# A change to a kernel

A Trainium2 kernel in raw Bass. Each change is traced through the code before it is run; then its result is given, and at the end why.

## The inputs

From the reference program:

~~~python
kernel_name = 'mk_adj_preln_d2_adj_r2_a1f990'
_drawn_inputs = setup_inputs
def setup_inputs(seed: int=0):
    np.random.seed(seed)
    _w = jnp.asarray
    def _rec_inputs():
        import jax
        import jax.numpy as jnp
        _gk = jax.random.key(seed)
        x = -0.0005207 + 1.001 * jax.random.normal(jax.random.fold_in(_gk, 1), (4096, 128), jnp.float32)
        _a = jax.random.bernoulli(jax.random.fold_in(_gk, 2), 0.00195312, (4096, 4096))
        _a = jnp.logical_or(_a, jnp.eye(4096, dtype=bool))
        _af = _a.astype(jnp.float32)
        adj = _af
        return (x, adj)
    x, adj = _rec_inputs()
    def _L0_gnn_setup():
        import jax, jax.numpy as jnp
        import numpy as np
        N = 4096
        D_IN = 128
        D_OUT = 128
        key = jax.random.key(seed)
        k_x, k_a, k_w, k_bias = jax.random.split(key, 4)
        x = jax.random.normal(k_x, (N, D_IN), dtype=jnp.float32)
        A_shape = jax.random.randint(k_a, (N, N), 0, 2).astype(jnp.float32)
        A_shape = A_shape.at[jnp.arange(N), jnp.arange(N)].set(1.0)
        lim = 1.0 / np.sqrt(D_IN)
        W = jax.random.uniform(k_w, (D_OUT, D_IN), jnp.float32, -lim, lim)
        bias = jax.random.uniform(k_bias, (D_OUT,), jnp.float32, -lim, lim)
        b = jnp.ones((1,), dtype=jnp.float32)
        return {'x': x, 'A_shape': A_shape, 'W': W, 'bias': bias, 'b': b}
    _L0_gnn_all = _L0_gnn_setup()
    _L0_gnn_in = {k: v for k, v in _L0_gnn_all.items() if k in ('W', 'bias', 'b')}
    del _L0_gnn_all
    def _L1_gnn_setup():
        import jax, jax.numpy as jnp
        import numpy as np
        EPS = 1e-08
        NEG = -10000000000.0
        def _l2norm(v):
            n = jnp.sqrt(jnp.sum(v * v, axis=-1, keepdims=True))
            return v / jnp.maximum(n, EPS)
        key = jax.random.key(seed)
        k1, k2, k3 = jax.random.split(key, 3)
        N, M, D = (4096, 4096, 128)
        x = jax.random.normal(k1, (N, D), dtype=jnp.float32)
        y = jax.random.normal(k2, (M, D), dtype=jnp.float32)
        adj = (jax.random.uniform(k3, (N, M)) < 0.02).astype(jnp.float32)
        adj = adj.at[jnp.arange(N), jnp.arange(N) % M].set(1.0)
        return {'x': x, 'y': y, 'adj': adj}
    _L1_gnn_all = _L1_gnn_setup()
    _L1_gnn_in = {k: v for k, v in _L1_gnn_all.items() if k in ('y',)}
    del _L1_gnn_all
    return {'x': x, 'adj': adj, 'L0_gnn_W': _L0_gnn_in['W'], 'L0_gnn_bias': _L0_gnn_in['bias'], 'L0_gnn_b': _L0_gnn_in['b'], 'L1_gnn_y': _L1_gnn_in['y']}
def setup_inputs(seed=0):
    import zlib
    import numpy as np
    out = dict(_drawn_inputs(seed))
    spreads = {}
    factors = {}
    for name, (base, spread) in spreads.items():
        noise = np.random.default_rng([zlib.crc32(name.encode()), seed]).standard_normal(out[name].shape)
        drawn = base * np.exp(spread * noise) if base else spread * noise
        out[name] = jnp.asarray(drawn.astype(out[name].dtype))
    for name, factor in factors.items():
        out[name] = (out[name] * factor).astype(out[name].dtype)
    return out
~~~

## The kernel

This version passes the check below. Parts that the changes do not touch are left out, as marked.

~~~python
from contextlib import ExitStack
import concourse.bass as bass
from concourse import mybir
F32 = mybir.dt.float32
F16 = mybir.dt.float16
BF16 = mybir.dt.bfloat16
ALU = mybir.AluOpType
ACT = mybir.ActivationFunctionType
P = 128
LN_EPS = 1e-5
NORM_EPS = 1e-8
UNIT = 64.0
VALUE = 16.0
COS = 1.0 / (UNIT * UNIT)
LOG_SHIFT = 11 * 0.6931471805599453
def two_layers(nc, x, adj, W, bias, b, y, out):
    N, D = x.shape
    NT = N // P
    SUB = 4
    BLK = SUB * P
    NB = N // BLK
# ... lines 22 to 28 stand in the diff
    with ExitStack() as ctx:
        def sb(name, shape, dt):
            return ctx.enter_context(nc.sbuf_tensor(name, shape, dt))
        def ps(name, shape, dt):
            return ctx.enter_context(nc.psum_tensor(name, shape, dt))
        def sem(name):
            return ctx.enter_context(nc.semaphore(name))
        keys_hi = [sb(f"keys_hi{l}", [P, N], F16) for l in range(2)]
# ... lines 37 to 43 stand in the diff
        q_next = sb("q_next", [P, 2, BLK], F16)
        q_now = sb("q_now", [P, 2, BLK], F16)
        half_h = sb("half_h", [P, SUB, D], F32)
        base = sb("base", [P, SUB, D], F32)
        raw = [sb(f"raw{l}", [P, SUB, D + 1], F32) for l in range(2)]
        x_res = sb("x_res", [P, SUB, D], F32)
# ... lines 50 to 56 stand in the diff
        rstd = sb("rstd", [P, SUB], F32)
# ... lines 58 to 72 stand in the diff
        b_col = sb("b_col", [P, 1], F32)
# ... lines 74 to 96 stand in the diff
                return
            eng.wait_ge(s_[name], value)
        adj_blocks = adj.rearrange("(s u p) j -> s p u j", u=SUB, p=P)
        x_blocks = x.rearrange("(s u p) d -> s p u d", u=SUB, p=P)
        y_blocks = y.rearrange("(s u p) d -> s p u d", u=SUB, p=P)
        out_blocks = out.rearrange("(s u p) d -> s p u d", u=SUB, p=P)
        def block_of(dram, s):
            return dram[bass.ds(s, 1)].rearrange("s p u d -> (s p) u d") if not isinstance(s, int) else dram[s]
# ... lines 105 to 112 left out
        def pairs(eng, step):
            for kk in range(UNROLL):
                step(0, kk, True)
            with eng.Fori(1, ITERS) as it:
                for kk in range(UNROLL):
                    step(it, kk, False)
# ... lines 119 to 124 stand in the diff
        @block.sync
        def _(sp):
            sp.dma_start(w_in[:, :], W).then_inc(s_["const_loaded"], 16)
            sp.dma_start(bias_row[:, :], bias.rearrange("(a d) -> a d", a=1).to_broadcast((P, D))).then_inc(
# ... lines 129 to 196 stand in the diff
                for jj in range(2):
                    cols = bass.ds((2 * k + jj) * P, P)
                    k_hi, k_lo = keys_hi[layer][:, cols], keys_lo[layer][:, cols]
                    if layer == 0:
                        q_hi = keys_hi[0][:, bass.ds(s * BLK, BLK)]
                        q_lo = keys_lo[0][:, bass.ds(s * BLK, BLK)]
                    else:
                        q = q_next if isinstance(s, int) and s == NB - 1 else q_now
                        q_hi, q_lo = q[:, 0, :], q[:, 1, :]
                    o = dst[:, jj * BLK:(jj + 1) * BLK]
                    nc.tensor.matmul(o, k_hi, q_hi, start=True, stop=False)
# ... lines 208 to 224 stand in the diff
                if first:
                    wait(pe, "o_free", 2 * p)
                pe.wait_ge(s_["lo_ready"], G + 1)
                hi = wts[slot][:, :].bitcast(BF16).rearrange("p (c two) -> p two c", two=2)
                for u in range(SUB):
                    o = O[:, u // 2, (u % 2) * (D + 1):(u % 2 + 1) * (D + 1)]
                    for jj in range(2):
                        c0 = jj * BLK + u * P
# ... lines 233 to 242 left out
                        last = nc.tensor.matmul(o, w_lo, v[:, 0:D + 1], start=False, stop=final and jj == 1,
                                                skip_group_check=True)
                    if final and u == 1:
                        last.then_inc(s_["o_half"], 1)
# ... lines 247 to 268 stand in the diff
                    elif before is not None:
                        products(before, p - 1, G - LAG, PAIRS - LAG + kk, UNROLL - LAG + kk)
                pairs(pe, step)
                if before == 0:
                    turn_queries(block_before(layer, s, before))
            phases(pe, run)
            for kk in range(LAG):
                products(1, 2 * NB - 1, 2 * NB * PAIRS - LAG + kk, PAIRS - LAG + kk, UNROLL - LAG + kk)
# ... lines 277 to 304 stand in the diff
                    if half == 0:
                        act.wait_ge(s_["o_half"], p + 1)
                    else:
                        act.wait_ge(s_["pv_done"], PAIRS * (p + 1))
                    nc.scalar.activation(raw[layer][:, 2 * half:2 * half + 2, :],
                                         O[:, half, 0:2 * (D + 1)].rearrange("p (u c) -> p u c", u=2),
                                         ACT.Copy).then_inc(s_["o_free"], 1)
            def run(layer, s, p, before):
# ... lines 313 to 324 stand in the diff
                    if layer == 0:
                        nc.scalar.activation(e, S[kk % 2][:, :], ACT.Tanh, scale=tanh_scale[:, 0:1]).then_inc(
                            s_["scores_free"], 1)
                        act.wait_ge(s_["scores_free"], G + 1)
                        nc.scalar.activation(e, e, ACT.Exp, scale=8.0, bias=shift_col[:, 0:1]).then_inc(
                            s_["exp_ready"], 1)
                    else:
                        nc.scalar.activation(e, S[kk % 2][:, :], ACT.Exp, scale=COS).then_inc(
# ... lines 333 to 410 stand in the diff
                dve.wait_ge(s_["inv_sum_ready"], n + 1)
                dve.wait_ge(s_["xres_ready"], n + 1)
                wait(dve, "base_ready", n)
                for u in range(SUB):
                    last = nc.vector.scalar_tensor_tensor(out=x1[:, u, :], in0=raw[0][:, u, 0:D],
                                                          scalar=inv_sum[0][:, u:u + 1], in1=x_res[:, u, :],
                                                          op0=ALU.mult, op1=ALU.add)
                last.then_inc(s_["x1_ready"], 1)
                dve.wait_ge(s_["x1_ready"], n + 1)
# ... lines 420 to 426 left out
            def hidden_b(n):
                dve.wait_ge(s_["rstd_ready"], n + 1)
                for u in range(SUB):
                    last = nc.vector.tensor_scalar(h1[:, u, :], x1[:, u, :], mv[:, u, 0:1], rstd[:, u:u + 1],
                                                   ALU.subtract, ALU.mult)
                last.then_inc(s_["hpre_ready"], 1)
                dve.wait_ge(s_["hpre_ready"], n + 1)
# ... lines 434 to 440 stand in the diff
                dve.wait_ge(s_["ss_sum_ready"], n + 1)
                nc.vector.tensor_scalar(ss[:, :], ss[:, :], NORM_EPS ** 2 * COS, None, ALU.max).then_inc(
                    s_["ss_ready"], 1)
            def finish(n, p):
                dve.wait_ge(s_["o_free"], 2 * (p + 1))
                nc.vector.reciprocal(inv_sum[1][:, :], raw[1][:, :, D]).then_inc(s_["inv_out_ready"], 1)
                dve.wait_ge(s_["inv_out_ready"], n + 1)
                nc.vector.tensor_scalar(inv_sum[1][:, :], inv_sum[1][:, :], 0.5, None, ALU.mult).then_inc(
                    s_["inv_half_ready"], 1)
                dve.wait_ge(s_["inv_half_ready"], n + 1)
                dve.wait_ge(s_["base_ready"], n + 1)
                wait(dve, "stored", 16 * n)
# ... lines 453 to 456 left out
                last.then_inc(s_["res_ready"], 1)
            def run(layer, s, p, before):
                def step(it, kk, once):
                    k = UNROLL * it + kk
# ... lines 461 to 467 stand in the diff
                    hidden = once and before == 0
                    if hidden and kk == LAG + 1:
                        dve.wait_ge(s_["stats_ready"], block_before(layer, s, before) + 1)
                    w = wts[kk][:, :]
                    nc.vector.tensor_tensor(w.rearrange("p (t i) -> p t i", t=2),
                                            expo[kk % 2][:, :].rearrange("p (t i) -> p t i", t=2),
                                            mask_pair(s, k), ALU.mult).then_inc(s_["wts_ready"], 1)
                    if hidden and kk == LAG + 1:
                        hidden_stats(block_before(layer, s, before))
                    dve.wait_ge(s_["wts_ready"], G + 1)
                    hi = w.bitcast(BF16).rearrange("p (c two) -> p two c", two=2)[:, 1, :]
                    nc.vector.tensor_tensor(wts_lo[kk][:, :], w, hi, ALU.subtract).then_inc(s_["lo_ready"], 1)
                    if once and before is not None:
                        n = block_before(layer, s, before)
                        if before == 0 and kk == LAG:
                            hidden_a(n, p - 1)
                        if before == 0 and kk == LAG + 1:
# ... lines 485 to 490 stand in the diff
                    nc.vector.tensor_tensor(q_next[:, 1, :], TQ[:, :], q_next[:, 0, :],
                                            ALU.subtract).then_inc(s_["q_ready"], 1)
            phases(dve, run)
            finish(NB - 1, 2 * NB - 1)
# ... lines 495 to 501 stand in the diff
            nc.gpsimd.memset(value_col[:, :], VALUE)
            nc.gpsimd.memset(shift_col[:, :], LOG_SHIFT)
            for l in range(2):
# ... lines 505 to 552 stand in the diff
                    last = nc.gpsimd.tensor_tensor(x_res[:, u, :], x_res[:, u, :], bias_row[:, :], ALU.add)
                last.then_inc(s_["xres_ready"], 1)
            def hidden(n):
                pool.wait_ge(s_["mv_ready"], n + 1)
                nc.gpsimd.tensor_tensor(rstd[:, :], mv[:, :, 1], eps_col[:, :], ALU.add).then_inc(
                    s_["var_ready"], 1)
                pool.wait_ge(s_["var_ready"], n + 1)
                nc.gpsimd.tensor_tensor(rstd[:, :], rstd[:, :], neg_half[:, :], ALU.pow).then_inc(
                    s_["rstd_ready"], 1)
                pool.wait_ge(s_["ss_ready"], n + 1)
                nc.gpsimd.tensor_tensor(inv[:, :], ss[:, :], neg_half[:, :], ALU.pow).then_inc(s_["inv_ready"], 1)
                wait(pool, "q_T", n)
                pool.wait_ge(s_["inv_ready"], n + 1)
                nc.gpsimd.tensor_tensor(hn1[:, :, :], h1[:, :, :], inv[:, :].to_broadcast((P, SUB, D)),
                                        ALU.mult).then_inc(s_["hn_ready"], 1)
                nc.gpsimd.tensor_tensor(half_h[:, :, :], h1[:, :, :], pos_half[:, 0:1].to_broadcast((P, SUB, D)),
                                        ALU.mult).then_inc(s_["half_ready"], 1)
            def residual_out(n):
                wait(pool, "res_ready", n)
                pool.wait_ge(s_["half_ready"], n + 1)
                nc.gpsimd.tensor_tensor(base[:, :, :], half_h[:, :, :], x1[:, :, :], ALU.add).then_inc(
                    s_["base_ready"], 1)
            def move(n, scores_done):
                wait(pool, "scores_ready", scores_done)
                pool.wait_ge(s_["q_ready"], n + 1)
                residual_out(n)
                nc.gpsimd.tensor_copy(q_now[:, :, :].rearrange("p a i -> p (a i)").bitcast(F32),
# ... lines 580 to 591 stand in the diff
_INS = ['x', 'adj', 'L0_gnn_W', 'L0_gnn_bias', 'L0_gnn_b', 'L1_gnn_y']
# ... lines 593 to 610 left out
~~~

## The check

Each version is built for the chip and then run in the instruction-level simulator with its race detector on. The run must end, and the outputs must be finite and agree with the reference within bounds. A version can fail by a data race, a semaphore race, a deadlock, NaN or inf, wrong values, a read of memory that it has not written, or a refusal by the build. The simulator fills memory that was never written with NaN and refuses most reads of bytes that still belong to an earlier tile.

## Change 1, to the kernel above

~~~diff
--- before.py
+++ after.py
@@ -22,7 +22,8 @@
     PAIRS = NT // 2
     UNROLL = 4
     ITERS = PAIRS // UNROLL
-    CHUNK = 4 * P
+    QUARTER = N // ITERS
+    QT = QUARTER // P
     VCOL = 2 * D + 2
     LAG = 2
     assert D == P and PAIRS % UNROLL == 0
@@ -37,7 +38,7 @@
         keys_lo = [sb(f"keys_lo{l}", [P, N], F16) for l in range(2)]
         vals = [sb(f"vals{l}", [P, NT, VCOL], F16) for l in range(2)]
         mask = sb("mask", [P, 2, NT, BLK], BF16)
-        adj_in = [sb(f"adj_in{i}", [P, SUB, CHUNK], F32) for i in range(2)]
+        adj_in = [sb(f"adj_in{i}", [P, SUB, QUARTER], BF16) for i in range(2)]
         expo = [sb(f"expo{i}", [P, 2 * BLK], F32) for i in range(2)]
         wts = [sb(f"wts{i}", [P, 2 * BLK], F32) for i in range(UNROLL)]
         wts_lo = [sb(f"wts_lo{i}", [P, 2 * BLK], F16) for i in range(UNROLL)]
@@ -50,7 +51,6 @@
         x1 = sb("x1", [P, SUB, D], F32)
         h1 = sb("h1", [P, SUB, D], F32)
         hn1 = sb("hn1", [P, SUB, D], F32)
-        sq = sb("sq", [P, SUB, D], F32)
         res = sb("res", [P, SUB, D], F32)
         stats = sb("stats", [P, SUB, 6], F32)
         mv = sb("mv", [P, SUB, 2], F32)
@@ -58,15 +58,21 @@
         ss = sb("ss", [P, SUB], F32)
         inv = sb("inv", [P, SUB], F32)
         inv_sum = [sb(f"inv_sum{l}", [P, SUB], F32) for l in range(2)]
-        xg = [wts[g][:, 0:BLK].rearrange("p (u d) -> p u d", u=SUB) for g in range(2)]
-        yg = [wts[g][:, BLK:2 * BLK].rearrange("p (u d) -> p u d", u=SUB) for g in range(2)]
-        hg = [wts[2 + g][:, 0:BLK].rearrange("p (u d) -> p u d", u=SUB) for g in range(2)]
-        yng = [wts[2 + g][:, BLK:2 * BLK].rearrange("p (u d) -> p u d", u=SUB) for g in range(2)]
-        hT = [expo[g][:, 0:BLK] for g in range(2)]
-        vg = [expo[g][:, BLK:2 * BLK].rearrange("p (u d) -> p u d", u=SUB) for g in range(2)]
-        stats_g = [sb(f"stats_g{g}", [P, SUB, 6], F32) for g in range(2)]
-        mv_g = [sb(f"mv_g{g}", [P, SUB, 2], F32) for g in range(2)]
-        col_g = [sb(f"col_g{g}", [P, 6, SUB], F32) for g in range(2)]
+        RING = 4
+        hg = [wts[g // 2][:, g % 2 * BLK:(g % 2 + 1) * BLK].rearrange("p (u d) -> p u d", u=SUB)
+              for g in range(NB)]
+        hng = [wts_lo[g][:, :].bitcast(F32).rearrange("p (u d) -> p u d", u=SUB) for g in range(RING)]
+        hT = [expo[g // 2][:, g % 2 * BLK:(g % 2 + 1) * BLK] for g in range(RING)]
+        stats_g = [sb(f"stats_g{g}", [P, SUB, 6], F32) for g in range(NB)]
+        mv_g = [sb(f"mv_g{g}", [P, SUB, 2], F32) for g in range(NB)]
+        rstd_g = sb("rstd_g", [P, NB, SUB], F32)
+        ss_g = sb("ss_g", [P, NB, SUB], F32)
+        inv_g = sb("inv_g", [P, NB, SUB], F32)
+        y_in = sb("y_in", [P, SUB, D], F32)
+        y_big = res
+        y_unit = sb("y_unit", [P, SUB, D], F32)
+        ssy = sb("ssy", [P, SUB], F32)
+        invy = sb("invy", [P, SUB], F32)
         w_in = sb("w_in", [P, D], F32)
         w_T = sb("w_T", [P, D], F32)
         bias_row = sb("bias_row", [P, D], F32)
@@ -74,23 +80,25 @@
         tanh_scale = sb("tanh_scale", [P, 1], F32)
         shift_col = sb("shift_col", [P, 1], F32)
         ident = sb("ident", [P, P], F32)
-        ident_b = sb("ident_b", [P, P], BF16)
         neg_half = sb("neg_half", [P, SUB], F32)
         pos_half = sb("pos_half", [P, SUB], F32)
         eps_col = sb("eps_col", [P, SUB], F32)
         value_col = sb("value_col", [P, 1], F32)
         S = [ps(f"S{i}", [P, 2 * BLK], F32) for i in range(2)]
         O = ps("O", [P, 2, 512], F32)
-        AT = ps("AT", [P, 2 * BLK], BF16)
+        TV = ps("TV", [P, BLK], F32)
         TQ = ps("TQ", [P, BLK], F32)
+        hnT_ps = [S[0][:, 0:BLK], S[0][:, BLK:2 * BLK]]
+        hT_ps = [S[1][:, 0:BLK], S[1][:, BLK:2 * BLK]]
+        v_ps = [TV[:, :], O[:, 0, :]]
         names = """const_loaded zeros_ready idents_ready scale_ready wT_ready w_ready
-            x_loaded0 x_loaded1 y_loaded0 y_loaded1 g_stats g_mv g_var g_rstd g_pre g_h g_ss g_inv g_norm g_ssy_sum g_ssy g_invy
-            g_unit g_T g_hi g_lo g_hT g_v g_vs g_vhi_x g_vhi_y g_vlo
-            adj_loaded0 adj_loaded1 at_ready mask_ready scores_ready scores_free exp_ready
+            g_stats g_mv g_var g_rstd g_pre g_h g_ss g_inv g_unit g_T g_hi g_lo g_hT g_v g_vhi g_vlo
+            y_loaded y_ss y_ss_max y_inv y_unit_ready y_T y_hi y_lo y_vhi y_vlo
+            adj_loaded0 adj_loaded1 mask_ready scores_ready scores_free exp_ready
             wts_ready lo_ready pv_done o_half o_free
             xres_loaded xres_ready inv_sum_ready x1_ready stats_ready mv_ready var_ready rstd_ready hpre_ready
             h_ready ss_sum_ready ss_ready inv_ready hn_ready half_ready base_ready q_T q_hi q_ready moved
-            inv_out_ready inv_half_ready res_ready stored""".split()
+            inv_out_ready inv_half_ready res_ready stored""".split() + [f"x_loaded{g}" for g in range(NB)]
         s_ = {n: sem(n) for n in names}
         def wait(eng, name, value):
             if isinstance(value, int) and value <= 0:
@@ -119,6 +127,8 @@
         def mask_pair(s, k):
             first = (s % 2) * NT + 2 * k
             return mask[:, :, :, :].rearrange("p a t i -> p (a t) i")[:, bass.ds(first, 2), :]
+        def with_y(p):
+            return isinstance(p, int) and p < 2
         def block_before(layer, s, before):
             return {(0, 0): s - 1, (1, 0): s + 1, (0, 1): s - 2, (1, 1): s - 1}[(layer, before)]
         block = ctx.enter_context(nc.Block())
@@ -129,68 +139,66 @@
                 s_["const_loaded"], 16)
             sp.dma_start(b_col[:, :], b.rearrange("(a d) -> a d", a=1).to_broadcast((P, 1))).then_inc(
                 s_["const_loaded"], 16)
-            def load_group(g, i):
-                if not isinstance(g, int):
-                    sp.wait_ge(s_["g_vlo"], 2 * (g - 1))
-                sp.dma_start(xg[i], block_of(x_blocks, g)).then_inc(s_[f"x_loaded{i}"], 16)
-                sp.dma_start(yg[i], block_of(y_blocks, g)).then_inc(s_[f"y_loaded{i}"], 16)
-            def load_chunk(s, c):
-                n = (NT // 4) * s + c
-                if not (isinstance(n, int) and n < 2):
-                    sp.wait_ge(s_["at_ready"], 2 * n - 2)
-                sp.dma_start(adj_in[c % 2][:, :, :],
-                             block_of(adj_blocks, s)[:, :, c * CHUNK:(c + 1) * CHUNK]).then_inc(
-                    s_[f"adj_loaded{c % 2}"], 16)
-            def load_rows(s):
-                for c in range(NT // 4):
-                    load_chunk(s, c)
-                sp.wait_ge(s_["x1_ready"], s)
-                sp.dma_start(x_res[:, :, :], block_of(x_blocks, s)).then_inc(s_["xres_loaded"], 16)
-            def store(s):
-                sp.wait_ge(s_["res_ready"], s + 1)
-                sp.dma_start(block_of(out_blocks, s), res[:, :, :]).then_inc(s_["stored"], 16)
-            load_group(0, 0)
-            load_group(1, 1)
-            load_chunk(0, 0)
-            load_chunk(0, 1)
-            with sp.Fori(1, NB // 2) as g:
-                load_group(2 * g, 0)
-                load_group(2 * g + 1, 1)
-            for c in range(2, NT // 4):
-                load_chunk(0, c)
+            for g in range(NB):
+                sp.dma_start(hg[g], x_blocks[g]).then_inc(s_[f"x_loaded{g}"], 16)
             sp.dma_start(x_res[:, :, :], x_blocks[0]).then_inc(s_["xres_loaded"], 16)
-            load_rows(1)
-            load_rows(2)
-            with sp.Fori(3, NB) as s:
-                store(s - 3)
-                load_rows(s)
-            for s in range(NB - 3, NB):
-                store(s)
-            sp.wait_ge(s_["stored"], 16 * NB)
+            def load_y(g):
+                wait(sp, "y_unit_ready", g)
+                sp.dma_start(y_in[:, :, :], block_of(y_blocks, g)).then_inc(s_["y_loaded"], 16)
+            def turn_adj(s, quarters):
+                for q in quarters:
+                    if not isinstance(s, int):
+                        sp.wait_ge(s_["wts_ready"], PAIRS * (2 * s - 2) + UNROLL * (q + 1))
+                    wait(sp, "mask_ready", 16 * SUB * (ITERS * s + q))
+                    sp.wait_ge(s_[f"adj_loaded{q % 2}"], 16 * (ITERS // 2 * s + q // 2 + 1))
+                    for u in range(SUB):
+                        sp.dma_start_transpose(
+                            mask[:, :, :, :].rearrange("p a t i -> p (a t) i")[
+                                :, bass.ds((s % 2) * NT + q * QT, QT), u * P:(u + 1) * P],
+                            adj_in[q % 2][:, u, :]).then_inc(s_["mask_ready"], 16)
+            load_y(0)
+            turn_adj(0, range(ITERS))
+            for q in range(ITERS):
+                turn_adj(1, [q])
+                load_y(q + 1)
+            for g in range(ITERS + 1, NB):
+                load_y(g)
+            with sp.Fori(2, NB) as s:
+                turn_adj(s, range(ITERS))
         @block.tensor
         def _(pe):
             pe.wait_ge(s_["idents_ready"], 1)
             pe.wait_ge(s_["const_loaded"], 48)
             nc.tensor.transpose(TQ[:, 0:P], w_in[:, :], ident[:, :]).then_inc(s_["wT_ready"], 1)
-            with pe.Fori(0, NB // 2) as g2:
-                for i in range(2):
-                    g = 2 * g2 + i
-                    pe.wait_ge(s_["g_unit"], 1 + g)
-                    for u in range(SUB):
-                        nc.tensor.transpose(S[i][:, u * P:(u + 1) * P], hg[i][:, u, :], ident[:, :])
-                    for u in range(SUB):
-                        last = nc.tensor.transpose(S[i][:, BLK + u * P:BLK + (u + 1) * P], yng[i][:, u, :],
-                                                   ident[:, :])
-                    last.then_inc(s_["g_T"], 1)
-                for i in range(2):
-                    g = 2 * g2 + i
-                    pe.wait_ge(s_["g_hT"], 1 + g)
-                    if i == 0:
-                        pe.wait_ge(s_["w_ready"], 1)
-                    for u in range(SUB):
-                        last = nc.tensor.matmul(O[:, i, u * P:(u + 1) * P], hT[i][:, u * P:(u + 1) * P],
-                                                w_T[:, :], start=True, stop=True)
-                    last.then_inc(s_["g_v"], 1)
+            def start_turn(g):
+                pe.wait_ge(s_["g_unit"], 1 + g)
+                wait(pe, "g_hi", g - 1)
+                wait(pe, "g_lo", g - 1)
+                for u in range(SUB):
+                    nc.tensor.transpose(hnT_ps[g % 2][:, u * P:(u + 1) * P], hng[g % RING][:, u, :], ident[:, :])
+                for u in range(SUB):
+                    last = nc.tensor.transpose(hT_ps[g % 2][:, u * P:(u + 1) * P], hg[g][:, u, :], ident[:, :])
+                last.then_inc(s_["g_T"], 1)
+            def start_values(g):
+                pe.wait_ge(s_["g_hT"], 1 + g)
+                if g == 0:
+                    pe.wait_ge(s_["w_ready"], 1)
+                wait(pe, "g_vlo", g - 1)
+                for u in range(SUB):
+                    last = nc.tensor.matmul(v_ps[g % 2][:, u * P:(u + 1) * P], hT[g % RING][:, u * P:(u + 1) * P],
+                                            w_T[:, :], start=True, stop=True)
+                last.then_inc(s_["g_v"], 1)
+            for t in range(NB + 1):
+                if t < NB:
+                    start_turn(t)
+                if t >= 1:
+                    start_values(t - 1)
+            def turn_y(g):
+                pe.wait_ge(s_["y_unit_ready"], g + 1)
+                wait(pe, "y_lo", g)
+                for u in range(SUB):
+                    last = nc.tensor.transpose(TQ[:, u * P:(u + 1) * P], y_unit[:, u, :], ident[:, :])
+                last.then_inc(s_["y_T"], 1)
             def scores(layer, s, G, k, kk):
                 wait(pe, "scores_free", G - 1)
                 dst = S[kk % 2]
@@ -208,17 +216,6 @@
                     nc.tensor.matmul(o, k_hi, q_lo, start=False, stop=False)
                     last = nc.tensor.matmul(o, k_lo, q_hi, start=False, stop=True)
                 last.then_inc(s_["scores_ready"], 1)
-            def turn_adj(s, it, kk):
-                if kk % 2 == 0:
-                    pe.wait_ge(s_[f"adj_loaded{kk // 2}"], 16 * (ITERS * s + it + 1))
-                wait(pe, "mask_ready", PAIRS * s + UNROLL * it + kk)
-                src = adj_in[(kk // 2) % 2][:, :, :].bitcast(BF16).rearrange("p u (j two) -> p u two j", two=2)
-                for jj in range(2):
-                    for u in range(SUB):
-                        c0 = (2 * (kk % 2) + jj) * P
-                        last = nc.tensor.transpose(AT[:, (jj * SUB + u) * P:(jj * SUB + u + 1) * P],
-                                                   src[:, u, 1, c0:c0 + P], ident_b[:, :])
-                last.then_inc(s_["at_ready"], 1)
             def products(layer, p, G, k, slot):
                 first = isinstance(k, int) and k == 0
                 final = isinstance(k, int) and k == PAIRS - 1
@@ -247,22 +244,25 @@
                 last.then_inc(s_["pv_done"], 1)
             def turn_queries(n):
                 pe.wait_ge(s_["hn_ready"], n + 1)
+                pe.wait_ge(s_["y_lo"], NB)
                 wait(pe, "q_ready", n)
                 for u in range(SUB):
                     last = nc.tensor.transpose(TQ[:, u * P:(u + 1) * P], hn1[:, u, :], ident[:, :])
                 last.then_inc(s_["q_T"], 1)
             def run(layer, s, p, before):
                 if before is None:
-                    pe.wait_ge(s_["g_vlo"], 2 * NB)
+                    pe.wait_ge(s_["g_vlo"], NB)
                 if layer == 1 and isinstance(s, int) and s == NB - 1:
                     pe.wait_ge(s_["q_ready"], s + 1)
                 elif layer == 1:
                     pe.wait_ge(s_["moved"], s + 1)
+                if isinstance(p, int) and p == 2:
+                    pe.wait_ge(s_["y_vlo"], NB)
                 def step(it, kk, once):
                     k = UNROLL * it + kk
                     G = PAIRS * p + k
-                    if layer == 0:
-                        turn_adj(s, it, kk)
+                    if with_y(p) and kk == UNROLL - 1:
+                        turn_y(ITERS * p + it)
                     scores(layer, s, G, k, kk)
                     if not once or kk >= LAG:
                         products(layer, p, G - LAG, k - LAG, (kk - LAG) % UNROLL)
@@ -277,28 +277,44 @@
         @block.scalar
         def _(act):
             act.wait_ge(s_["wT_ready"], 1)
-            nc.scalar.activation(w_T[:, :], TQ[:, 0:P], ACT.Copy).then_inc(s_["w_ready"], 1)
-            with act.Fori(0, NB // 2) as g2:
-                for i in range(2):
-                    g = 2 * g2 + i
-                    act.wait_ge(s_["g_T"], 1 + g)
-                    cols = bass.ds(g * BLK, BLK)
-                    nc.scalar.activation(hT[i], S[i][:, 0:BLK], ACT.Copy).then_inc(s_["g_hT"], 1)
-                    nc.scalar.activation(keys_hi[0][:, cols], S[i][:, 0:BLK], ACT.Copy).then_inc(s_["g_hi"], 1)
-                    nc.scalar.activation(keys_hi[1][:, cols], S[i][:, BLK:2 * BLK], ACT.Copy).then_inc(
-                        s_["g_hi"], 1)
-                for i in range(2):
-                    g = 2 * g2 + i
-                    act.wait_ge(s_["g_v"], 1 + g)
-                    for u in range(SUB):
-                        last = nc.scalar.activation(vg[i][:, u, :], O[:, i, u * P:(u + 1) * P], ACT.Copy,
-                                                    scale=col_g[i][:, 3, u:u + 1])
-                    last.then_inc(s_["g_vs"], 1)
-                    for u in range(SUB):
-                        last = nc.scalar.activation(vals[0][:, bass.ds(g * SUB + u, 1), 0:D].rearrange("p a d -> p (a d)"),
-                                                    O[:, i, u * P:(u + 1) * P], ACT.Copy,
-                                                    scale=col_g[i][:, 3, u:u + 1])
-                    last.then_inc(s_["g_vhi_x"], 1)
+            nc.scalar.activation(w_T[:, :], TQ[:, 0:P], ACT.Copy, scale=VALUE).then_inc(s_["w_ready"], 1)
+            def start_h(g):
+                act.wait_ge(s_["g_pre"], g + 1)
+                nc.scalar.activation(hg[g], hg[g], ACT.Relu).then_inc(s_["g_h"], 1)
+                act.wait_ge(s_["g_h"], g + 1)
+                wait(act, "g_T", g - RING + 1)
+                for u in range(SUB):
+                    last = nc.scalar.activation(hng[g % RING][:, u, :], hg[g][:, u, :], ACT.Square,
+                                                scale=1.0 / UNIT, accum_out=ss_g[:, g, u:u + 1])
+                last.then_inc(s_["g_ss"], 1)
+            def start_keys(g):
+                act.wait_ge(s_["g_T"], g + 1)
+                wait(act, "g_v", g - RING + 1)
+                nc.scalar.activation(hT[g % RING], hT_ps[g % 2], ACT.Copy).then_inc(s_["g_hT"], 1)
+                nc.scalar.activation(keys_hi[0][:, g * BLK:(g + 1) * BLK], hnT_ps[g % 2], ACT.Copy).then_inc(
+                    s_["g_hi"], 1)
+            def start_values(g):
+                act.wait_ge(s_["g_v"], g + 1)
+                nc.scalar.activation(vals[0][:, g * SUB:(g + 1) * SUB, 0:D],
+                                     v_ps[g % 2].rearrange("p (u d) -> p u d", u=SUB), ACT.Copy).then_inc(
+                    s_["g_vhi"], 1)
+            for t in range(NB + 2):
+                if t < NB:
+                    start_h(t)
+                if 1 <= t <= NB:
+                    start_keys(t - 1)
+                if t >= 2:
+                    start_values(t - 2)
+            def y_squares(g):
+                act.wait_ge(s_["y_loaded"], 16 * (g + 1))
+                wait(act, "y_T", g)
+                for u in range(SUB):
+                    last = nc.scalar.activation(y_unit[:, u, :], y_in[:, u, :], ACT.Square, scale=1.0 / UNIT,
+                                                accum_out=ssy[:, u:u + 1])
+                last.then_inc(s_["y_ss"], 1)
+            def store(n):
+                act.wait_ge(s_["res_ready"], n + 1)
+                act.dma_start(block_of(out_blocks, n), res[:, :, :]).then_inc(s_["stored"], 16)
             def evacuate(layer, n, p):
                 wait(act, "x1_ready" if layer == 0 else "res_ready", n)
                 for half in range(2):
@@ -313,12 +329,8 @@
                 def step(it, kk, once):
                     k = UNROLL * it + kk
                     G = PAIRS * p + k
-                    if layer == 0:
-                        act.wait_ge(s_["at_ready"], PAIRS * s + k + 1)
-                        if not isinstance(s, int):
-                            act.wait_ge(s_["wts_ready"], PAIRS * (p - 1) + k + 1)
-                        nc.scalar.activation(mask_pair(s, k), AT[:, :].rearrange("p (t i) -> p t i", t=2),
-                                             ACT.Copy).then_inc(s_["mask_ready"], 1)
+                    if with_y(p) and kk == 0:
+                        y_squares(ITERS * p + it)
                     act.wait_ge(s_["scores_ready"], G + 1)
                     wait(act, "wts_ready", G - 1)
                     e = expo[kk % 2][:, :]
@@ -333,78 +345,78 @@
                             s_["scores_free"], 1)
                     if once and kk == LAG - 1 and before is not None:
                         evacuate(before, block_before(layer, s, before), p - 1)
+                    if with_y(p) and kk == UNROLL - 1:
+                        g = ITERS * p + it
+                        act.wait_ge(s_["y_T"], g + 1)
+                        nc.scalar.activation(keys_hi[1][:, bass.ds(g * BLK, BLK)], TQ[:, :], ACT.Copy).then_inc(
+                            s_["y_hi"], 1)
                 pairs(act, step)
                 if before == 0:
                     n = block_before(layer, s, before)
                     act.wait_ge(s_["q_T"], n + 1)
                     wait(act, "moved", n)
                     nc.scalar.activation(q_next[:, 0, :], TQ[:, :], ACT.Copy).then_inc(s_["q_hi"], 1)
-            act.wait_ge(s_["g_vhi_x"], NB)
-            act.wait_ge(s_["g_vlo"], 2 * NB)
+                if layer == 0 and not (isinstance(s, int) and s == 0):
+                    act.wait_ge(s_["x1_ready"], s)
+                    act.dma_start(x_res[:, :, :], block_of(x_blocks, s)).then_inc(s_["xres_loaded"], 16)
+                if before == 1:
+                    store(block_before(layer, s, before))
+            act.wait_ge(s_["g_vlo"], NB)
             act.wait_ge(s_["scale_ready"], 1)
             phases(act, run)
             evacuate(1, NB - 1, 2 * NB - 1)
+            store(NB - 1)
+            act.wait_ge(s_["stored"], 16 * NB)
         @block.vector
         def _(dve):
-            with dve.Fori(0, NB // 2) as g2:
-                for i in range(2):
-                    g = 2 * g2 + i
-                    dve.wait_ge(s_[f"x_loaded{i}"], 16 * (1 + g2))
-                    for u in range(SUB):
-                        last = nc.vector.bn_stats(stats_g[i][:, u, :], xg[i][:, u, :])
-                    last.then_inc(s_["g_stats"], 1)
-                for i in range(2):
-                    g = 2 * g2 + i
-                    dve.wait_ge(s_["g_stats"], g + 1)
-                    dve.wait_ge(s_[f"y_loaded{i}"], 16 * (1 + g2))
-                    for u in range(SUB):
-                        last = nc.vector.tensor_tensor_reduce(out=yng[i][:, u, :], in0=yg[i][:, u, :],
-                                                              in1=yg[i][:, u, :], scale=COS, scalar=0.0,
-                                                              op0=ALU.mult, op1=ALU.add,
-                                                              accum_out=col_g[i][:, 4, u:u + 1])
-                    last.then_inc(s_["g_ssy_sum"], 1)
-                    for u in range(SUB):
-                        last = nc.vector.bn_aggr(mv_g[i][:, u, :], stats_g[i][:, u, :])
-                    last.then_inc(s_["g_mv"], 1)
-                for i in range(2):
-                    dve.wait_ge(s_["g_ssy_sum"], 2 * g2 + i + 1)
-                    nc.vector.tensor_scalar(col_g[i][:, 4, :], col_g[i][:, 4, :], NORM_EPS ** 2 * COS, None,
-                                            ALU.max).then_inc(s_["g_ssy"], 1)
-                for i in range(2):
-                    g = 2 * g2 + i
-                    dve.wait_ge(s_["g_rstd"], 1 + g)
-                    for u in range(SUB):
-                        last = nc.vector.tensor_scalar(hg[i][:, u, :], xg[i][:, u, :], mv_g[i][:, u, 0:1],
-                                                       col_g[i][:, 0, u:u + 1], ALU.subtract, ALU.mult)
-                    last.then_inc(s_["g_pre"], 1)
-                for i in range(2):
-                    dve.wait_ge(s_["g_pre"], 2 * g2 + i + 1)
-                    nc.vector.tensor_scalar(hg[i], hg[i], 0.0, None, ALU.max).then_inc(s_["g_h"], 1)
-                for i in range(2):
-                    dve.wait_ge(s_["g_h"], 2 * g2 + i + 1)
-                    for u in range(SUB):
-                        last = nc.vector.tensor_tensor_reduce(out=hT[i][:, u * D:(u + 1) * D], in0=hg[i][:, u, :],
-                                                              in1=hg[i][:, u, :], scale=COS, scalar=0.0,
-                                                              op0=ALU.mult, op1=ALU.add,
-                                                              accum_out=col_g[i][:, 1, u:u + 1])
-                    last.then_inc(s_["g_ss"], 1)
-                for i in range(2):
-                    g = 2 * g2 + i
-                    cols = bass.ds(g * BLK, BLK)
-                    dve.wait_ge(s_["g_hi"], 2 * g + 2)
-                    for l in range(2):
-                        nc.vector.tensor_tensor(keys_lo[l][:, cols], S[i][:, l * BLK:(l + 1) * BLK],
-                                                keys_hi[l][:, cols], ALU.subtract).then_inc(s_["g_lo"], 1)
-                for i in range(2):
-                    g = 2 * g2 + i
-                    tiles = bass.ds(g * SUB, SUB)
-                    dve.wait_ge(s_["g_vhi_x"], g + 1)
-                    dve.wait_ge(s_["g_vhi_y"], g + 1)
-                    nc.vector.tensor_tensor(vals[0][:, tiles, D + 2:VCOL], vg[i], vals[0][:, tiles, 0:D],
-                                            ALU.subtract).then_inc(s_["g_vlo"], 1)
-                    nc.vector.scalar_tensor_tensor(out=vals[1][:, tiles, D + 2:VCOL], in0=yg[i], scalar=VALUE,
-                                                   in1=vals[1][:, tiles, 0:D], op0=ALU.mult,
-                                                   op1=ALU.subtract).then_inc(s_["g_vlo"], 1)
+            def start_stats(g):
+                dve.wait_ge(s_[f"x_loaded{g}"], 16)
+                for u in range(SUB):
+                    last = nc.vector.bn_stats(stats_g[g][:, u, :], hg[g][:, u, :])
+                last.then_inc(s_["g_stats"], 1)
+            def start_mv(g):
+                dve.wait_ge(s_["g_stats"], g + 1)
+                for u in range(SUB):
+                    last = nc.vector.bn_aggr(mv_g[g][:, u, :], stats_g[g][:, u, :])
+                last.then_inc(s_["g_mv"], 1)
+            def start_norm(g):
+                dve.wait_ge(s_["g_rstd"], g + 1)
+                for u in range(SUB):
+                    last = nc.vector.tensor_scalar(hg[g][:, u, :], hg[g][:, u, :], mv_g[g][:, u, 0:1],
+                                                   rstd_g[:, g, u:u + 1], ALU.subtract, ALU.mult)
+                last.then_inc(s_["g_pre"], 1)
+            def start_keys(g):
+                dve.wait_ge(s_["g_hi"], g + 1)
+                cols = slice(g * BLK, (g + 1) * BLK)
+                nc.vector.tensor_tensor(keys_lo[0][:, cols], hnT_ps[g % 2], keys_hi[0][:, cols],
+                                        ALU.subtract).then_inc(s_["g_lo"], 1)
+            def start_values(g):
+                dve.wait_ge(s_["g_vhi"], g + 1)
+                tiles = slice(g * SUB, (g + 1) * SUB)
+                nc.vector.tensor_tensor(vals[0][:, tiles, D + 2:VCOL],
+                                        v_ps[g % 2].rearrange("p (u d) -> p u d", u=SUB),
+                                        vals[0][:, tiles, 0:D], ALU.subtract).then_inc(s_["g_vlo"], 1)
+            start_stats(0)
+            for t in range(NB + 4):
+                if t + 1 < NB:
+                    start_stats(t + 1)
+                if t < NB:
+                    start_mv(t)
+                if 1 <= t <= NB:
+                    start_norm(t - 1)
+                if 3 <= t < NB + 3:
+                    start_keys(t - 3)
+                if t >= 4:
+                    start_values(t - 4)
+            def y_low(g):
+                dve.wait_ge(s_["y_vhi"], g + 1)
+                tiles = bass.ds(g * SUB, SUB)
+                nc.vector.tensor_tensor(vals[1][:, tiles, D + 2:VCOL], y_big[:, :, :], vals[1][:, tiles, 0:D],
+                                        ALU.subtract).then_inc(s_["y_vlo"], 1)
+                dve.wait_ge(s_["y_hi"], g + 1)
+                cols = bass.ds(g * BLK, BLK)
+                nc.vector.tensor_tensor(keys_lo[1][:, cols], TQ[:, :], keys_hi[1][:, cols],
+                                        ALU.subtract).then_inc(s_["y_lo"], 1)
             def hidden_a(n, p):
                 dve.wait_ge(s_["o_free"], 2 * (p + 1))
                 nc.vector.reciprocal(inv_sum[0][:, :], raw[0][:, :, D]).then_inc(s_["inv_sum_ready"], 1)
@@ -434,7 +446,7 @@
                 nc.vector.tensor_scalar(h1[:, :, :], h1[:, :, :], 0.0, None, ALU.max).then_inc(s_["h_ready"], 1)
                 dve.wait_ge(s_["h_ready"], n + 1)
                 for u in range(SUB):
-                    last = nc.vector.tensor_tensor_reduce(out=sq[:, u, :], in0=h1[:, u, :], in1=h1[:, u, :],
+                    last = nc.vector.tensor_tensor_reduce(out=hn1[:, u, :], in0=h1[:, u, :], in1=h1[:, u, :],
                                                           scale=COS, scalar=0.0, op0=ALU.mult, op1=ALU.add,
                                                           accum_out=ss[:, u:u + 1])
                 last.then_inc(s_["ss_sum_ready"], 1)
@@ -461,7 +473,7 @@
                     G = PAIRS * p + k
                     if layer == 0:
                         dve.wait_ge(s_["exp_ready"], PAIRS * s + k + 1)
-                        dve.wait_ge(s_["mask_ready"], PAIRS * s + k + 1)
+                        dve.wait_ge(s_["mask_ready"], 16 * SUB * (ITERS * s + it + 1))
                     else:
                         dve.wait_ge(s_["scores_free"], G + 1)
                     wait(dve, "pv_done", G - UNROLL + 1)
@@ -485,6 +497,8 @@
                             hidden_b(n)
                         if before == 1 and kk == LAG:
                             finish(n, p - 1)
+                    if with_y(p) and kk == UNROLL - 1:
+                        y_low(ITERS * p + it)
                 pairs(dve, step)
                 if before == 0:
                     dve.wait_ge(s_["q_hi"], block_before(layer, s, before) + 1)
@@ -495,7 +509,6 @@
         @block.gpsimd
         def _(pool):
             nc.gpsimd.memset(ident[:, :], 0.0)
-            nc.gpsimd.memset(ident_b[:, :], 0.0)
             nc.gpsimd.memset(neg_half[:, :], -0.5)
             nc.gpsimd.memset(pos_half[:, :], 0.5)
             nc.gpsimd.memset(eps_col[:, :], LN_EPS)
@@ -505,48 +518,63 @@
                 last = nc.gpsimd.memset(vals[l][:, :, D:D + 1], VALUE)
             last.then_inc(s_["zeros_ready"], 1)
             pool.wait_ge(s_["zeros_ready"], 1)
-            for m in (ident, ident_b):
-                last = nc.gpsimd.affine_select(out=m[:, :], in_=m[:, :], compare_op=ALU.not_equal, fill=1.0,
-                                               base=0, pattern=[[-1, P]], channel_multiplier=1)
-            last.then_inc(s_["idents_ready"], 1)
+            nc.gpsimd.affine_select(out=ident[:, :], in_=ident[:, :], compare_op=ALU.not_equal, fill=1.0,
+                                    base=0, pattern=[[-1, P]], channel_multiplier=1).then_inc(
+                s_["idents_ready"], 1)
+            def load_adj(s, quarters):
+                for q in quarters:
+                    wait(pool, "mask_ready", 16 * SUB * (ITERS * s + q - 1))
+                    pool.dma_start(adj_in[q % 2][:, :, :],
+                                   block_of(adj_blocks, s)[:, :, q * QUARTER:(q + 1) * QUARTER]).then_inc(
+                        s_[f"adj_loaded{q % 2}"], 16)
+            load_adj(0, (0, 1))
             pool.wait_ge(s_["const_loaded"], 48)
             nc.gpsimd.tensor_scalar(tanh_scale[:, :], b_col[:, :], COS / 8.0, 1.0, ALU.mult, ALU.mult).then_inc(
                 s_["scale_ready"], 1)
-            with pool.Fori(0, NB // 2) as g2:
-                for i in range(2):
-                    g = 2 * g2 + i
-                    c = col_g[i]
-                    pool.wait_ge(s_["g_mv"], 1 + g)
-                    nc.gpsimd.tensor_tensor(c[:, 0, :], mv_g[i][:, :, 1], eps_col[:, :], ALU.add).then_inc(
-                        s_["g_var"], 1)
-                    pool.wait_ge(s_["g_var"], 1 + g)
-                    nc.gpsimd.tensor_tensor(c[:, 0, :], c[:, 0, :], neg_half[:, :], ALU.pow).then_inc(
-                        s_["g_rstd"], 1)
-                for i in range(2):
-                    g = 2 * g2 + i
-                    c = col_g[i]
-                    tiles = bass.ds(g * SUB, SUB)
-                    pool.wait_ge(s_["g_ssy"], 1 + g)
-                    nc.gpsimd.tensor_tensor(c[:, 5, :], c[:, 4, :], neg_half[:, :], ALU.pow).then_inc(
-                        s_["g_invy"], 1)
-                    pool.wait_ge(s_["g_invy"], 1 + g)
-                    nc.gpsimd.tensor_tensor(yng[i], yg[i], c[:, 5, :].to_broadcast((P, SUB, D)), ALU.mult)
-                    nc.gpsimd.tensor_tensor(vals[1][:, tiles, 0:D], yg[i],
-                                            value_col[:, :].to_broadcast((P, SUB, D)),
-                                            ALU.mult).then_inc(s_["g_vhi_y"], 1)
-                for i in range(2):
-                    g = 2 * g2 + i
-                    c = col_g[i]
-                    pool.wait_ge(s_["g_ss"], 1 + g)
-                    nc.gpsimd.tensor_tensor(c[:, 2, :], c[:, 1, :], neg_half[:, :], ALU.pow).then_inc(
-                        s_["g_inv"], 1)
-                    nc.gpsimd.tensor_tensor(c[:, 3, :], c[:, 1, :], pos_half[:, :], ALU.pow).then_inc(
-                        s_["g_inv"], 1)
-                    pool.wait_ge(s_["g_inv"], 2 * g + 2)
-                    nc.gpsimd.tensor_tensor(c[:, 3, :], c[:, 3, :], value_col[:, :].to_broadcast((P, SUB)),
-                                            ALU.mult).then_inc(s_["g_norm"], 1)
-                    nc.gpsimd.tensor_tensor(hg[i], hg[i], c[:, 2, :].to_broadcast((P, SUB, D)),
-                                            ALU.mult).then_inc(s_["g_unit"], 1)
+            def start_rstd(g):
+                pool.wait_ge(s_["g_mv"], g + 1)
+                nc.gpsimd.tensor_tensor(rstd_g[:, g, :], mv_g[g][:, :, 1], eps_col[:, :], ALU.add).then_inc(
+                    s_["g_var"], 1)
+                pool.wait_ge(s_["g_var"], g + 1)
+                nc.gpsimd.tensor_tensor(rstd_g[:, g, :], rstd_g[:, g, :], neg_half[:, :], ALU.pow).then_inc(
+                    s_["g_rstd"], 1)
+            def start_unit(g):
+                pool.wait_ge(s_["g_ss"], g + 1)
+                nc.gpsimd.tensor_tensor(inv_g[:, g, :], ss_g[:, g, :], neg_half[:, :], ALU.pow).then_inc(
+                    s_["g_inv"], 1)
+                pool.wait_ge(s_["g_inv"], g + 1)
+                nc.gpsimd.tensor_tensor(hng[g % RING], hg[g], inv_g[:, g, :].to_broadcast((P, SUB, D)),
+                                        ALU.mult).then_inc(s_["g_unit"], 1)
+            for t in range(NB + 1):
+                if t == 3:
+                    load_adj(0, (2,))
+                if t == 6:
+                    load_adj(0, (3,))
+                if t < NB:
+                    start_rstd(t)
+                if t >= 1:
+                    start_unit(t - 1)
+            def y_group(g):
+                pool.wait_ge(s_["y_ss"], g + 1)
+                wait(pool, "y_vlo", g)
+                nc.gpsimd.tensor_tensor(y_big[:, :, :], y_in[:, :, :], value_col[:, :].to_broadcast((P, SUB, D)),
+                                        ALU.mult)
+                nc.gpsimd.tensor_scalar(ssy[:, :], ssy[:, :], NORM_EPS ** 2 * COS, 3e38, ALU.max,
+                                        ALU.min).then_inc(s_["y_ss_max"], 1)
+                pool.wait_ge(s_["y_ss_max"], g + 1)
+                nc.gpsimd.tensor_tensor(invy[:, :], ssy[:, :], neg_half[:, :], ALU.pow).then_inc(s_["y_inv"], 1)
+                pool.wait_ge(s_["y_inv"], g + 1)
+                nc.gpsimd.tensor_tensor(y_unit[:, :, :], y_in[:, :, :], invy[:, :].to_broadcast((P, SUB, D)),
+                                        ALU.mult).then_inc(s_["y_unit_ready"], 1)
+                nc.gpsimd.tensor_copy(vals[1][:, bass.ds(g * SUB, SUB), 0:D], y_big[:, :, :]).then_inc(
+                    s_["y_vhi"], 1)
+            load_adj(1, (0, 1))
+            y_group(0)
+            load_adj(1, (2,))
+            y_group(1)
+            load_adj(1, (3,))
+            y_group(2)
+            y_group(3)
             def residual(n):
                 pool.wait_ge(s_["xres_loaded"], 16 * (n + 1))
                 for u in range(SUB):
@@ -580,12 +608,22 @@
                                       q_next[:, :, :].rearrange("p a i -> p (a i)").bitcast(F32)).then_inc(
                     s_["moved"], 1)
             residual(0)
+            y_group(ITERS)
             hidden(0)
+            load_adj(2, (0, 1))
+            with pool.Fori(ITERS + 1, 2 * ITERS) as g:
+                y_group(g)
             move(0, 0)
-            with pool.Fori(1, NB - 1) as n:
+            with pool.Fori(1, NB - 2) as n:
                 residual(n)
                 hidden(n)
+                load_adj(n + 1, (2, 3))
+                load_adj(n + 2, (0, 1))
                 move(n, PAIRS * (2 * n + 1))
+            residual(NB - 2)
+            hidden(NB - 2)
+            load_adj(NB - 1, (2, 3))
+            move(NB - 2, PAIRS * (2 * NB - 3))
             residual(NB - 1)
             hidden(NB - 1)
             residual_out(NB - 1)
~~~

### Trace

1. Hunks in order.
 - CHUNK becomes QUARTER=1024 and QT=8, with NT=32, NB=8, PAIRS=16, ITERS=4.
 - `adj_in` becomes BF16 [P,4,1024] and `sq` goes.
 - The startup views become `hg` (8 halves of `wts`), `hng` (4 `wts_lo` as F32) and `hT` (4 halves of `expo`). `y_in` and `y_unit` are new, and `y_big = res`.
 - `AT` and `ident_b` go, and PSUM gains `TV`. Semaphores are renamed and `x_loaded{g}` added.
 - SP now loads x and y and transposes adj by DMA into `mask`.
 - PE, ACT, DVE and Pool get a skewed startup. The y work moves into phases 0 and 1.
 - ACT takes over the x_res loads and the stores. `hidden_b` scratch becomes `hn1`. DVE waits on `mask_ready` in units of 64. Pool loads adj with a cast.

2. SBUF bytes per partition.
 - Large: keys 32768, vals 33024, mask 65536, adj_in 16384, expo 8192, wts 16384, wts_lo 8192, together 180480.
 - q buffers 4096, half_h and base 4096, raw 4128, x_res 2048, x1/h1/hn1/res 8192, y_in and y_unit 4096 give 207136.
 - Small tensors: 208 (stats, mv, rstd, ss, inv, inv_sum), 768+256 (stats_g, mv_g), 384, 32, 1536 (w_in, w_T, bias_row), 512 (ident), 64. Total 210896.
 - The Trainium skill gives about 208 KiB usable, which leaves about 1,900; 32-byte padding on some thirty small tensors costs under 1 KiB. PSUM is S 4 + O 2 + TV 1 + TQ 1 = 8 banks. Names come to 75 semaphores.

3. Startup buffers. `start_turn(g)` waits `g_hi` and `g_lo` at g-1, so group g-2 has left `hnT_ps[g % 2]`. ACT reads `hT_ps` before its `g_hi` instruction, so that half is free too. The two parities are different banks. `start_values` waits `g_vlo` g-1 for TV or O bank 0, and DVE reads a bank only after ACT's `g_vhi` or `g_hi`. `hng` reuse is held by `g_T` g-3, and `hT` reuse by `g_v` g-3. No pair of engines meets on one bank.

4. Could the skew deadlock? At t=5, ACT `start_h(5)` needs DVE norm(5), in DVE trip 6. Before it DVE needs keys(2) and values(1), both made by ACT in trip 3. Pool rstd(5) needs mv(5) from DVE trip 5 and unit(3) before it, whose `g_ss` is from ACT trip 3. PE turn(5) needs `g_lo` 4, group 3, in DVE trip 6, fed by ACT trip 4. PE values(4) needs group 2's `g_vlo`, also DVE trip 6. Every edge goes to earlier work; at t=0 the waits drop out, and at the tail DVE runs to values(7) at t=11.

5. Aliases at the start of the phases. ACT waits `g_vlo` 8 and PE waits it too. It follows the last `g_lo`, `g_vhi` and `g_v`, so `expo`, `S` and `O` are free. DVE's first `wts` write waits on `exp_ready`, and PE's reads of `hg` and `hng` precede that.

6. Startup values. Before, v was the unit row times W, scaled by norm·VALUE. Now raw h is transposed and `w_T` carries `scale=VALUE`, the same product. Square with `scale=1.0 / UNIT` sums x²/4096, which is COS·x².

7. Adj loads. Quarter q into slot q%2 waits `16 * SUB * (ITERS * s + q - 1)`, so the quarter two before is transposed. SP waits `adj_loaded` at 16(2s+q//2+1); for s=3, q=0 that is the seventh slot-0 load, correct. The cast DMA is on Pool, where the Trainium skill places casts, and 0/1 are exact in BF16.

8. Mask. SP issues a quarter only after `mask_ready` has the full count of all previous ones, so a multiple of 64 cannot be filled by later completions. All transposes are on the SP queue, so there is one transposing stream. Overwrite: block s-2 is last read in layer 1 at p=2s-2, and the wait is `PAIRS * (2 * s - 2) + UNROLL * (q + 1)`, exactly quarter q's four pairs. For s=2, q=0 that is 36. Out [128,8,128] with rows of 256 bytes matches a [128,1024] two-byte source and is aligned; the builder's treatment of the register offset is not shown.

9. The y chain, g=0. ACT squares `y_in` into `y_unit`, Pool makes y_big, invy and y_unit, PE turns to TQ, ACT makes the high part, DVE the low. `load_y(1)` waits `y_unit_ready` 1, which follows both ACT's and Pool's reads of `y_in`. ACT's next write of `y_unit` and `ssy` waits `y_T` 1. Pool's next y_big waits `y_vlo` 1. TQ reuse waits `y_lo`.

10. Does SP block Pool? SP issues turn(1,0), load_y(1), turn(1,1), load_y(2) and so on. Pool loads (1,0),(1,1) before y_group(0), (1,2) after it and (1,3) after y_group(1). load_y(3) needs turn(1,2), whose load precedes y_group(1). Load (1,3) needs six quarters, reached after load_y(1), which needs only y_group(0). No cycle.

11. p=1. DVE at kk=3 blocks in `hidden_b` on Pool's `hidden(0)`, which sits behind `y_group(4)`. That needs `y_ss` 5 from ACT at kk=0 and `y_vlo` 4 from p=0, so it proceeds. Then y_groups 5 to 7 follow the remaining trips. `turn_queries` waits `y_lo` 8 before taking TQ. At p=2 PE adds `y_vlo` 8, so both parts of keys and vals exist.

12. `hn1` as scratch. Could DVE overwrite it while PE still transposes block n-1? DVE ended that run on `q_hi`, which ACT raises after `q_T`. Pool then writes `hn1` only after `ss_ready`, behind `ss_sum_ready`.

13. `res` as y_big. `finish(0)` runs at p=3; y_low(7) is earlier on DVE and had waited `y_vhi`, Pool's last read. y_low's `y_vlo` read is covered by DVE's own later `wts_ready` waits.

14. ACT's x_res load at the end of layer 0 block s waits `x1_ready` s, raised by `hidden_a(s-1)` in the phase after block s-1. `residual(n)` then finds 16(n+1). `store(n)` waits `res_ready` n+1 from the same phase; `finish(n+1)` waits `stored`. The final store gives 128.

15. Pool's steady loop, n=1. load_adj(2,(2,3)) needs 9 and 10 quarters, reached at `wts_ready` 36 and 40 in p=2. load_adj(3,(0,1)) needs 11 and 12, at 44 and 48. hidden(1) is already issued, and p=2 completes without `move(1)`, which p=4 needs. Last, n=5 loads 6(2,3) and 7(0,1), and the tail loads 7(2,3).

16. No step leaves a fault open. The riskiest access is the DMA transpose into a mask half still being read, closed by `sp.wait_ge(s_["wts_ready"], PAIRS * (2 * s - 2) + UNROLL * (q + 1))`. The remaining doubt is the tight space and the builder's acceptance of the register-offset transpose. The forecast is a pass.

Verdict before the run: it passes the check (chance of passing: 75 in 100).

### Result

The version passed the check.

## Why change 1 passed

A near version deadlocked:

~~~text
DeadlockException: Deadlock detected!
simulate(): machine quiescent with 40 timeline(s) still parked — deadlock:
  core 0 I-3478: parked on SemWait { wait: SyncWait { sync_type: semaphore, id: 135, ant_name: Some("scores_ready"), wait_mode: sem_ge_imm, wait_value: Some(4), wait_reg: None }, receive_overhead_ns: 4 }
  core 0 I-4129: parked on SemWait { wait: SyncWait { sync_type: semaphore, id: 137, ant_name: Some("exp_ready"), wait_mode: sem_ge_imm, wait_value: Some(4), wait_reg: None }, receive_overhead_ns: 11 }
[cut]
~~~

From that version to this one:

~~~diff
--- before.py
+++ after.py
@@ -522,11 +522,11 @@
                                     base=0, pattern=[[-1, P]], channel_multiplier=1).then_inc(
                 s_["idents_ready"], 1)
-            def load_adj(s):
-                for q in range(ITERS):
+            def load_adj(s, quarters):
+                for q in quarters:
                     wait(pool, "mask_ready", 16 * SUB * (ITERS * s + q - 1))
                     pool.dma_start(adj_in[q % 2][:, :, :],
                                    block_of(adj_blocks, s)[:, :, q * QUARTER:(q + 1) * QUARTER]).then_inc(
                         s_[f"adj_loaded{q % 2}"], 16)
-            load_adj(0)
+            load_adj(0, (0, 1))
             pool.wait_ge(s_["const_loaded"], 48)
             nc.gpsimd.tensor_scalar(tanh_scale[:, :], b_col[:, :], COS / 8.0, 1.0, ALU.mult, ALU.mult).then_inc(
@@ -547,4 +547,8 @@
                                         ALU.mult).then_inc(s_["g_unit"], 1)
             for t in range(NB + 1):
+                if t == 3:
+                    load_adj(0, (2,))
+                if t == 6:
+                    load_adj(0, (3,))
                 if t < NB:
                     start_rstd(t)
@@ -565,8 +569,11 @@
                 nc.gpsimd.tensor_copy(vals[1][:, bass.ds(g * SUB, SUB), 0:D], y_big[:, :, :]).then_inc(
                     s_["y_vhi"], 1)
-            load_adj(1)
+            load_adj(1, (0, 1))
             y_group(0)
-            with pool.Fori(1, ITERS) as g:
-                y_group(g)
+            load_adj(1, (2,))
+            y_group(1)
+            load_adj(1, (3,))
+            y_group(2)
+            y_group(3)
             def residual(n):
                 pool.wait_ge(s_["xres_loaded"], 16 * (n + 1))
@@ -604,5 +611,5 @@
             y_group(ITERS)
             hidden(0)
-            load_adj(2)
+            load_adj(2, (0, 1))
             with pool.Fori(ITERS + 1, 2 * ITERS) as g:
                 y_group(g)
@@ -611,8 +618,10 @@
                 residual(n)
                 hidden(n)
-                load_adj(n + 2)
+                load_adj(n + 1, (2, 3))
+                load_adj(n + 2, (0, 1))
                 move(n, PAIRS * (2 * n + 1))
             residual(NB - 2)
             hidden(NB - 2)
+            load_adj(NB - 1, (2, 3))
             move(NB - 2, PAIRS * (2 * NB - 3))
             residual(NB - 1)
~~~

The rule comes from the code: Pool runs in program order, so an adj load parked on `mask_ready` also holds back every y group behind it.

The tightest place is block 1. SP alternates `turn_adj(1, [q])` with `load_y(q + 1)`, and `load_y(1)` waits `y_unit_ready` 1, which only `y_group(0)` raises. The near version put all of `load_adj(1)` before `y_group(0)`. Its q=3 load waits `mask_ready` 384, six quarters; SP can finish only five before `load_y(1)`. Pool waits for SP and SP for Pool.

PE then stops in `turn_y(0)`, ahead of the fourth scores. The message fits: `scores_ready` is awaited at 4 and `exp_ready` at 4. The PE, SP and Pool parks are in the cut part, so that link is likely, though the printed code gives the cycle.

The passing version issues `load_adj(1, (0, 1))`, `y_group(0)`, `load_adj(1, (2,))`, `y_group(1)`, `load_adj(1, (3,))`.

By the code, two later cycles go too (not run). `load_adj(2)` at q=2 needed nine quarters, hence `wts_ready` 36 in p=2, before y groups 5 to 7. `load_adj(3)` at q=2 needed `wts_ready` 68 in p=4, before `move(1)`.

On a chip. No chip run of this version is shown, and a pass in the simulator leaves that open.

The trace in hindsight. The forecast was right. Step 10 decided it: it ran SP's alternation against Pool's split loads and found that load (1,3) needs six quarters and only `y_group(0)`. Step 15 closed the later load orderings with counts that recompute: `wts_ready` 36, 40, 44, 48. Step 11's `y_ss` 5 recomputes too, but that step passed over `load_adj(2, (0, 1))`, which stands ahead of y groups 5 to 7; its waits are `mask_ready` 448 and 512, seven and eight quarters, all from blocks 0 and 1, and on SP these need no y group later than `y_group(2)`, which stands earlier on Pool, so it closes no cycle.

One slip, in step 1: "ACT takes over the x_res loads". Block 0's load stays on SP, `sp.dma_start(x_res[:, :, :], x_blocks[0])`; ACT takes blocks 1 to 7.

The byte total 210896 and the 75 semaphores recount correctly. The pass settles both open doubts of step 16 for this build: the space fits and the transpose at a register offset is accepted.

To carry over. When loads that wait on another queue's progress are moved to an in-order engine, count for each load what that queue must already have finished, and check that none of it needs work placed later on the same engine.
